# A change to a kernel

A Trainium2 kernel in Tile for eight cores. Each change is traced through the code before it is run; then its result is given, and at the end why.

## The inputs

From the reference program:

~~~python
kernel_name = 'mk_hybrid_d1_jaxref_r4_c8ff23'
~~~

The reference program's inputs, by name, type and shape, before any split over the cores:

~~~text
L0_attn_a_x: bfloat16 [2, 2048, 512]
L0_attn_a_conv_w: bfloat16 [3, 512, 384]
L0_attn_a_conv_b: bfloat16 [384]
L0_attn_a_wq: bfloat16 [128, 8, 64]
L0_attn_a_bq: bfloat16 [8, 64]
L0_attn_a_wk: bfloat16 [128, 8, 64]
L0_attn_a_bk: bfloat16 [8, 64]
L0_attn_a_wv: bfloat16 [128, 8, 64]
L0_attn_a_bv: bfloat16 [8, 64]
L0_attn_a_wo: bfloat16 [8, 64, 128]
L0_attn_a_bo: bfloat16 [128]
L0_attn_a_proj_w: bfloat16 [128, 512]
L0_attn_a_proj_b: bfloat16 [512]
L0_attn_b_Wq: bfloat16 [512, 512]
L0_attn_b_Wk: bfloat16 [512, 512]
L0_attn_b_Wv: bfloat16 [512, 512]
L0_attn_b_Wo: bfloat16 [512, 512]
L0_ffn_A: bfloat16 [8, 64, 512]
L0_ffn_B: bfloat16 [8, 512, 64]
L0_ffn_Wr: bfloat16 [8, 512]
L0_ffn_br: bfloat16 [8]
~~~

## The kernel

This version passes the check below.

~~~python
import math
from contextlib import ExitStack
import concourse.bass as bass
from concourse import mybir
BF = mybir.dt.bfloat16
F32 = mybir.dt.float32
U32 = mybir.dt.uint32
ALU = mybir.AluOpType
AF = mybir.ActivationFunctionType
AX = mybir.AxisListType.X
NCH = 4
SW = 194
def input_shard_spec():
    return {}
class Plan:
    LAG = 0.2
    def __init__(self):
        self.free = {"pe": 0.0, "act": 0.0, "dve": 0.0, "pool": 0.0}
        self.live = []
        self.now = self.end = 0.0
        self.last = self.entry = self.dry = None
    def charge(self, eng, cost):
        if self.dry is not None:
            self.dry.append(eng)
            return
        begin = max(self.now, self.free.get(eng, 0.0))
        self.free[eng] = self.end = begin + cost
    def probe(self, stream):
        first, self.dry = [], []
        for _ in stream:
            first.append(self.dry[0] if self.dry else None)
            self.dry = []
        first.append(self.dry[0] if self.dry else None)
        self.dry = None
        return first
    def start(self, at, *parts, rank=0, eng=None):
        def stream():
            for g in parts:
                self.entry.steps = None
                if callable(g):
                    g = g()
                if isinstance(g, tuple):
                    first, g = g
                    if first:
                        self.entry.steps = iter(first[1:] + [None])
                        self.entry.eng = first[0]
                    yield self.now
                if g is not None:
                    yield from g
        entry = Stream()
        entry.ready, entry.gen, entry.rank, entry.steps, entry.eng, entry.base = at, stream(), rank, None, eng, eng
        self.live.append(entry)
        return entry
    def after(self, *entries, lag=0.0):
        while any(e in self.live for e in entries):
            yield self.now + 0.3
        yield self.now + lag
    def begin(self, e):
        if e.eng is None:
            return e.ready
        if e.eng == "any":
            return max(e.ready, min(self.free["act"], self.free["dve"]))
        return max(e.ready, self.free[e.eng])
    def run(self, until=None):
        while self.live and (until is None or until in self.live):
            e = min(self.live, key=lambda e: (self.begin(e), e.rank))
            self.now = self.end = e.ready
            self.entry = e
            started = e.steps
            try:
                t = next(e.gen)
                e.ready = self.end + self.LAG if t is None else t
                if e.steps is None:
                    e.eng = e.base
                elif started is e.steps:
                    e.eng = next(e.steps, None)
            except StopIteration:
                self.live.remove(e)
class Stream:
    pass
class Metered:
    def __init__(self, plan, eng, key):
        self.plan, self.eng, self.key, self.last = plan, eng, key, None
    def __getattr__(self, name):
        f = getattr(self.eng, name)
        if name == "partition_id":
            return f
        def call(*args, **kw):
            p = self.plan
            if p.dry is not None:
                return p.charge(self.key, 0.0)
            if p.last is not self.key and p.end > p.now:
                p.now = p.end + p.LAG
            p.last = self.key
            o = args[0] if args else kw["out"]
            src = args[1] if len(args) > 1 and hasattr(args[1], "shape") else kw.get("in_", o)
            n = 1
            for d in (src if name == "tensor_reduce" else o).shape[1:]:
                n *= d
            if self.key == "pe":
                n = 128 if name == "transpose" else n
                c = max(n * 0.00048, 0.03)
            elif self.key == "act":
                c = 0.055 + 0.00084 * n
            elif self.key == "dve":
                fast = src.dtype == BF and name not in ("bn_stats", "copy_predicated")
                c = 0.07 + (0.00052 if fast else 0.00104) * n + (0.06 if n < 32 else 0.0)
            else:
                c = 0.5
            p.charge(self.key, c)
            return f(*args, **kw)
        return call
def kernel(tc, ins, outs):
    nc = tc.nc
    out = outs[0]
    plan = Plan()
    pe, act, dve, pool, sp = nc.tensor, nc.scalar, nc.vector, nc.gpsimd, nc.sync
    i = {k.replace("L0_", ""): v for k, v in ins.items()}
    x = i["attn_a_x"]
    cap = lambda *s: (slice(None),) * len(s)
    with ExitStack() as es:
        cst = es.enter_context(tc.sbuf_pool(name="cst", bufs=1))
        wk = es.enter_context(tc.sbuf_pool(name="wk", bufs=4))
        mix = es.enter_context(tc.sbuf_pool(name="mix", bufs=1))
        def T(name, shape, dt=BF):
            return cst.tile(shape, dt, name=name)
        def M(name, shape, kb, dt=BF, **kw):
            return mix.tile(shape, dt, name=name, offset=1024 * kb, **kw)
        act.preload_act_table_set("natural_log_exp_and_others")
        pid = sp.partition_id()
        b_id = pid // 4
        c_id = pid % 4
        x_all = M("x_all", [128, NCH, 512], 29)
        xv = x.rearrange("b (j c p) d -> b c p j d", j=4, c=4)[bass.ds(b_id, 1), bass.ds(c_id, 1)]
        xv = xv.rearrange("b c p j d -> (b c p) j d")
        sp.dma_start(out=x_all[:, 0:1, :], in_=xv[:, 0:1, :])
        cw = M("cw", [128, 3, 4, 384], 20)
        cwv = i["attn_a_conv_w"].rearrange("w (k p) m -> p w k m", p=128)
        for w in range(3):
            act.dma_start(out=cw[:, w], in_=cwv[:, w])
        xh = T("xh", [8, 512])
        xf = x.rearrange("b t d -> (b t) d")
        base = b_id * 2048 + c_id * 128
        sp.dma_start(out=xh[0:2, :], in_=xf[bass.ds((base + 4094) % 4096, 2), :])
        for j in range(1, NCH):
            sp.dma_start(out=xh[2 * j : 2 * j + 2, :], in_=xf[bass.ds(base + (512 * j - 2), 2), :])
        brow = T("brow", [13, 128])
        act.dma_start(out=brow[0:3, :], in_=i["attn_a_conv_b"].rearrange("(m p) -> m p", p=128))
        act.dma_start(out=brow[3:7, :], in_=i["attn_a_bq"].rearrange("(m h) k -> m (h k)", h=2))
        act.dma_start(out=brow[7:11, :], in_=i["attn_a_bv"].rearrange("(m h) k -> m (h k)", h=2))
        act.dma_start(out=brow[11:12, :], in_=i["attn_a_bo"].rearrange("(m p) -> m p", p=128))
        wqa, wka, wva = T("wqa", [128, 512]), T("wka", [128, 512]), T("wva", [128, 512])
        for t, n in ((wqa, "wq"), (wka, "wk"), (wva, "wv")):
            sp.dma_start(out=t[:], in_=i["attn_a_" + n].rearrange("d h k -> d (h k)"))
        sp.dma_start(out=x_all[:, 1:4, :], in_=xv[:, 1:4, :])
        woa = T("woa", [128, 4, 128])
        sp.dma_start(out=woa[:], in_=i["attn_a_wo"].rearrange("(m h) k o -> (h k) m o", h=2))
        pw = T("pw", [128, 512])
        sp.dma_start(out=pw[:], in_=i["attn_a_proj_w"][:, :])
        pb = T("pb", [128, 512])
        sp.dma_start(out=pb[:], in_=i["attn_a_proj_b"].rearrange("(o d) -> o d", o=1).partition_broadcast(128))
        brr = T("brr", [128, 8])
        sp.dma_start(out=brr[:], in_=i["ffn_br"].rearrange("(o d) -> o d", o=1).partition_broadcast(128))
        wr = T("wr", [8, 512])
        sp.dma_start(out=wr[:], in_=i["ffn_Wr"][:, :])
        araw = M("araw", [128, 4, 512], 16)
        sp.dma_start(out=araw[:], in_=i["ffn_A"].rearrange("(m e) r d -> (e r) m d", e=2))
        braw_in, braw = M("braw_in", [128, 8, 4, 64], 8), M("braw", [128, 4, 8, 64], 12)
        sp.dma_start(out=braw_in[:].rearrange("p e o r -> p e (o r)"), in_=i["ffn_B"].rearrange("e (p o) r -> p e (o r)", o=4))
        wqk, wqk_in = T("wqk", [128, 4, 8, 2, 64]), M("wqk_in", [128, 4, 2, 512], 0)
        sp.dma_start(out=wqk_in[:, :, 0, :], in_=i["attn_b_Wq"].rearrange("(k p) m -> p k m", p=128))
        sp.dma_start(out=wqk_in[:, :, 1, :], in_=i["attn_b_Wk"].rearrange("(k p) m -> p k m", p=128))
        wvb, wob = T("wvb", [128, 4, 512]), T("wob", [128, 4, 512])
        sp.dma_start(out=wvb[:], in_=i["attn_b_Wv"].rearrange("(k p) m -> p k m", p=128))
        sp.dma_start(out=wob[:], in_=i["attn_b_Wo"].rearrange("(k p) m -> p k m", p=128))
        idf = T("idf", [128, 128])
        dve.memset(idf[:], 0.0)
        pool.affine_select(out=idf[:], in_=idf[:], compare_op=ALU.not_equal, fill=1.0, base=0, pattern=[[-1, 128]], channel_multiplier=1)
        cmask = T("cmask", [128, 512])
        dve.memset(cmask[:], 0.0)
        pool.affine_select(out=cmask[:], in_=cmask[:], compare_op=ALU.is_ge, fill=-1e9, base=0, pattern=[[0, 4], [-1, 128]], channel_multiplier=1)
        eps, neghalf = T("eps", [128, 1], F32), T("neghalf", [128, 1], F32)
        dve.memset(neghalf[:], -0.5)
        dve.memset(eps[:], 1e-5)
        pool.tensor_copy(braw[:], braw_in[:].rearrange("p e o r -> p o e r"))
        for q in range(2):
            pool.tensor_copy(wqk[:, :, :, q, :], wqk_in[:, :, q, :].rearrange("p k (r d) -> p k r d", d=64))
        iota8 = T("iota8", [128, 8], F32)
        pool.iota(iota8[:], pattern=[[1, 8]], base=0, channel_multiplier=0, allow_small_or_imprecise_dtypes=True)
        one, fut = T("one", [128, 2, 128]), T("fut", [128, 2, 128])
        dve.memset(one[:], 1.0)
        pool.affine_select(out=fut[:], in_=one[:], compare_op=ALU.is_gt, fill=0.0, base=0, pattern=[[0, 2], [-1, 128]], channel_multiplier=1)
        hm = T("hm", [8, 8], F32)
        dve.memset(hm[:], 1.0)
        dve.memset(hm[0:2, 0:1], 0.0)
        dve.memset(hm[0:2, 4:5], 0.0)
        e_sel = T("e_sel", [128, 255])
        dve.memset(e_sel[:], 0.0)
        dve.memset(e_sel[:, 127:128], 1.0)
        send = [T(f"send{j}", [128, 8, SW]) for j in range(NCH)]
        recv = [T(f"recv{j}", [128, 8, SW]) for j in range(NCH)]
        crecv = [T(f"crecv{j}", [128, 8, 64]) for j in range(NCH)]
        orecv = [T(f"orecv{j}", [128, 8, 512]) for j in range(NCH)]
        vha = T("vha", [128, NCH, 8, 65])
        dve.memset(vha[:, :, :, 64:65], 1.0)
        for j in range(NCH):
            dve.memset(send[j][:, :, 128:SW].rearrange("p s (h v) -> p s h v", v=33)[:, :, :, 32:33], 1.0)
        xnT = M("xnT", [128, 4, NCH, 130], 33)
        x2 = [T(f"x2_{j}", [128, 512], F32) for j in range(NCH)]
        bias, biasb, bqs = T("bias", [128, 12], F32), T("biasb", [128, 12]), T("bqs", [128, 4], F32)
        pbx = M("pbx", [128, 512], 38, F32)
        AT, BS = T("AT", [128, 4, 512]), T("BS", [128, 4, 512])
        wrT = T("wrT", [128, 4, 8])
        qs = [T(f"qs{j}", [128, 512]) for j in range(NCH)]
        kp = [T(f"kp{j}", [128, 4, 512]) for j in range(NCH)]
        for j in range(NCH):
            pool.memset(kp[j][:].rearrange("p u t -> p (u t)").bitcast(U32), 0)
        shared = [t[:] for t in recv + crecv + orecv]
        cc = es.enter_context(tc.collective(replica_groups=[list(range(8))], shared_outs=shared, sems=12))
        psum = es.enter_context(tc.psum_pool(name="ps", bufs=1))
        pair = [psum.tile([128, 2, 512], F32, name=f"pair{n}") for n in range(4)]
        scr = [T(f"scr{j}", [128, 3, 1024]) for j in range(NCH)]
        tiny = [T(f"tiny{j}", [128, 256], F32) for j in range(NCH)]
        tiny_n = [0] * NCH
        def view(flat, shape, dt):
            n = 1
            for d in shape:
                n *= d
            if dt == BF and flat.dtype != BF:
                flat = flat.bitcast(BF)
            flat = flat[:, 0:n]
            if len(shape) == 1:
                return flat
            names = "abcd"[: len(shape)]
            return flat.rearrange(f"p ({' '.join(names)}) -> p {' '.join(names)}", **dict(zip(names, shape)))
        warm, late_phase = [False], [False]
        def keep_warm(bank, begin):
            if plan.dry is not None:
                return
            if not warm[0]:
                return
            n = min(int((begin - plan.free.get("pe", begin) - 0.1) / 0.131), 10)
            for _ in range(n):
                nc.tensor.matmul(bank[:, 0:256], lhsT=idf[:], rhs=cmask[:, 0:256], start=True, stop=True, skip_group_check=True)
        class Banks:
            def __init__(self, *banks, j=0):
                self.banks, self.n, self.j, self.m = banks, 0, j, 0
            def __call__(self, shape, dt=F32):
                b = self.banks[self.n % len(self.banks)]
                self.n += 1
                begin = plan.end + plan.LAG if plan.last != "pe" and plan.end > plan.now else plan.now
                keep_warm(pair[b // 2][:, b % 2, :], begin)
                return view(pair[b // 2][:, b % 2, :], shape[1:], dt)
            def sm(self, n, dt=F32):
                at = tiny_n[self.j]
                tiny_n[self.j] += n
                a = tiny[self.j][:, at : at + n]
                return a if dt == F32 else a.bitcast(dt)
            def sb(self, shape, dt=BF):
                self.m += 1
                return view(scr[self.j][:, self.m % 3, :], shape[1:], dt)
        def evac(o, i_):
            if plan.dry is not None:
                return plan.charge("any", 0.0)
            n = 1
            for d in o.shape[1:]:
                n *= d
            fast = i_.dtype == BF
            a = max(plan.free.get("act", 0), plan.now) + 0.055 + 0.00084 * n + (1.0 if late_phase[0] else 0.0)
            d = max(plan.free.get("dve", 0), plan.now) + 0.07 + (0.00052 if fast else 0.00104) * n
            (act.copy if a < d else dve.tensor_copy)(o, i_)
        pe, act, dve = Metered(plan, pe, "pe"), Metered(plan, act, "act"), Metered(plan, dve, "dve")
        mpool = Metered(plan, pool, "pool")
        def setup_bias(ps):
            tp = ps([128, 128], BF)
            pe.transpose(tp[:, 0:13], brow[:], idf[0:13, 0:13])
            dve.tensor_copy(bias[:], tp[:, 0:12])
            dve.tensor_copy(biasb[:], bias[:])
            yield
            pq = ps([128, 8])
            for m in range(4):
                pe.matmul(pq[:, m : m + 1], lhsT=wqa[:, m * 128 : (m + 1) * 128], rhs=biasb[:, 0:1], start=True, stop=True)
                pe.matmul(pq[:, 4 + m : 5 + m], lhsT=wva[:, m * 128 : (m + 1) * 128], rhs=biasb[:, 2:3], start=True, stop=True)
            yield
            dve.tensor_tensor(bqs[:], pq[:, 0:4], bias[:, 3:7], ALU.add)
            dve.tensor_scalar(bqs[:], bqs[:], 0.125, None, ALU.mult)
            dve.tensor_tensor(biasb[:, 7:11], pq[:, 4:8], bias[:, 7:11], ALU.add)
        def setup_pb(ps):
            po = ps([128, 1])
            for m in range(4):
                pe.matmul(po[:], lhsT=woa[:, m, :], rhs=biasb[:, 7 + m : 8 + m], start=(m == 0), stop=(m == 3))
            yield
            bob = ps.sb([128, 128])
            dve.tensor_scalar(bob[:], po[:].broadcast_to([128, 128]), bias[:, 11:12], None, ALU.add)
            yield
            pp = ps([128, 512])
            pe.matmul(pp[:], lhsT=bob[:], rhs=pw[:], start=True, stop=True)
            dve.tensor_tensor(pbx[:], pp[:], pb[:], ALU.add)
            for j in range(NCH):
                pool.tensor_tensor(x2[j][:], x_all[:, j, :], pbx[:], ALU.add)
        def setup_ffn(ps):
            for k2 in range(2):
                tp = ps([128, 2, 4, 128], BF)
                for k in range(2):
                    for m in range(4):
                        pe.transpose(tp[:, k, m, :], araw[:, m, (2 * k2 + k) * 128 : (2 * k2 + k + 1) * 128], idf[:])
                yield
                dve.tensor_copy(AT[:, 2 * k2 : 2 * k2 + 2, :], tp[:].rearrange("p k m n -> p k (m n)"))
            for m2 in range(2):
                tp = ps([128, 2, 4, 128], BF)
                for m in range(2):
                    for o in range(4):
                        mm = 2 * m2 + m
                        pe.transpose(tp[:, m, o, :], braw[:, o, 2 * mm : 2 * mm + 2, :].rearrange("p e r -> p (e r)"), idf[:])
                yield
                dve.tensor_copy(BS[:, 2 * m2 : 2 * m2 + 2, :].rearrange("p m (n o) -> p m o n", o=4), tp[:])
            tp = ps([128, 4, 8], BF)
            for k in range(4):
                pe.transpose(tp[:, k, :], wr[:, k * 128 : (k + 1) * 128], idf[0:8, 0:8])
            yield
            dve.tensor_copy(wrT[:], tp[:])
        def layernorm(src, ps, n=128, on_pool=False):
            st = ps.sm(6)
            mv = ps.sm(2)
            rs = ps.sm(2)
            xn = ps.sb([128, 512])
            dve.bn_stats(st[0:n], src)
            dve.bn_aggr(mv[0:n], st[0:n])
            if on_pool:
                dve.tensor_scalar(rs[0:n, 0:1], mv[0:n, 1:2], 1e-5, None, ALU.add)
            yield
            if on_pool:
                mpool.tensor_tensor(rs[0:n, 1:2], rs[0:n, 0:1], neghalf[0:n], ALU.pow)
            else:
                act.activation(rs[0:n, 0:1], mv[0:n, 1:2], AF.Ln, bias=eps[0:n], scale=1.0)
                act.activation(rs[0:n, 1:2], rs[0:n, 0:1], AF.Exp, scale=-0.5)
            yield
            dve.tensor_scalar(xn[0:n], src, mv[0:n, 0:1], rs[0:n, 1:2], ALU.subtract, ALU.mult)
            return xn
        def transpose512(src, dst, ps):
            tp = ps([128, 4, 128], BF)
            for k in range(4):
                pe.transpose(tp[:, k, :], src[:, k * 128 : (k + 1) * 128], idf[:])
            yield
            evac(dst, tp[:])
            yield
        def halo(ps):
            xn = yield from layernorm(xh[:], ps, 8)
            yield
            xm = ps.sb([128, 512])
            dpid = dve.partition_id()
            dve.tensor_scalar(xm[0:8], xn[0:8], hm[:, bass.ds(dpid, 1)], None, ALU.mult)
            tp = ps([128, 4, 8], BF)
            for k in range(4):
                pe.transpose(tp[:, k, :], xm[0:8, k * 128 : (k + 1) * 128], idf[0:8, 0:8])
            yield
            dve.tensor_copy(xnT[:, :, :, 0:2], tp[:].rearrange("p k (j t) -> p k j t", t=2))
        def stage_a_ln(j, ps):
            xn = yield from layernorm(x_all[:, j, :], ps)
            yield from transpose512(xn, xnT[:, :, j, 2:130], ps)
        def stage_a(j, ps):
            pc = ps([128, 3, 128])
            yield
            for m in range(3):
                for w in range(3):
                    for k in range(4):
                        pe.matmul(pc[:, m, :], lhsT=cw[:, w, k, m * 128 : (m + 1) * 128], rhs=xnT[:, k, j, w : w + 128], start=(w == 0 and k == 0), stop=(w == 2 and k == 3))
            yield
            qkvT = ps.sb([128, 3, 128])
            act.copy(qkvT[:], pc[:])
            qk = ps.sb([128, 8, 128])
            yield
            ph = [ps([128, 4, 128]) for q in range(2)]
            for q, wt in ((0, wqa), (1, wka)):
                for m in range(4):
                    pe.matmul(ph[q][:, m, :], lhsT=wt[:, m * 128 : (m + 1) * 128], rhs=qkvT[:, q, :], start=True, stop=True)
            yield
            dve.scalar_tensor_tensor(qk[:, 0:4, :], ph[0][:], 0.125, bqs[:].unsqueeze(2).broadcast_to([128, 4, 128]), ALU.mult, ALU.add)
            act.copy(qk[:, 4:8, :], ph[1][:])
            yield
            pv = ps([128, 512])
            pe.matmul(pv[:], lhsT=qkvT[:, 2, :], rhs=wva[:], start=True, stop=True)
            yield
            vh = vha[:, j]
            act.copy(vh[:, :, 0:64], pv[:].rearrange("p (h d) -> p h d", h=8))
            yield
            sc = [ps([128, 4, 128]) for r in range(2)]
            for r in range(2):
                pe.matmul(sc[r][:].rearrange("p m s -> p (m s)"), lhsT=idf[:], rhs=cmask[:], start=True, stop=False, skip_group_check=True)
            for m in range(4):
                for r in range(2):
                    pe.matmul(sc[r][:, m, :], lhsT=qk[64 * r : 64 * r + 64, m, :], rhs=qk[64 * r : 64 * r + 64, 4 + m, :], start=False, stop=True, skip_group_check=True)
            yield
            nm = ps.sm(8)
            p = ps.sb([128, 8, 128])
            for r in range(2):
                dve.tensor_reduce(nm[:, 4 * r : 4 * r + 4], sc[r][:], AX, ALU.max, negate=True)
            yield
            for h in range(8):
                act.activation(p[:, h, :], sc[h // 4][:, h % 4, :], AF.Exp, bias=nm[:, h : h + 1], scale=1.0)
            yield
            tp = ps([128, 8, 128], BF)
            for h in range(8):
                pe.transpose(tp[:, h, :], p[:, h, :], idf[:])
            yield
            pT = ps.sb([128, 8, 128])
            dve.tensor_copy(pT[:], tp[:])
            ctx = ps.sb([128, 4, 2, 64])
            yield
            cx = [ps([128, 4, 65]) for r in range(2)]
            for r in range(2):
                for m in range(4):
                    pe.matmul(cx[r][:, m, :], lhsT=pT[:, 4 * r + m, :], rhs=vh[:, 2 * m + r, :], start=True, stop=True, skip_group_check=True)
            yield
            for r in range(2):
                rc = ps.sm(4)
                dve.reciprocal(rc[:], cx[r][:, :, 64])
                dve.tensor_tensor(ctx[:, :, r, :], cx[r][:, :, 0:64], rc[:].unsqueeze(2).broadcast_to([128, 4, 64]), ALU.mult)
            yield
            tp = ps([128, 4, 128], BF)
            for m in range(4):
                pe.transpose(tp[:, m, :], ctx[:, m].rearrange("p r d -> p (r d)"), idf[:])
            yield
            cxT = ps.sb([128, 4, 128])
            dve.tensor_copy(cxT[:], tp[:])
            yield
            pm = ps([128, 128])
            for m in range(4):
                pe.matmul(pm[:], lhsT=woa[:, m, :], rhs=cxT[:, m, :], start=(m == 0), stop=(m == 3))
            yield
            mh = ps.sb([128, 128])
            act.copy(mh[:], pm[:])
            yield
            po = ps([128, 512])
            pe.matmul(po[:], lhsT=mh[:], rhs=pw[:], start=True, stop=True)
            yield
            dve.tensor_tensor(x2[j][:], po[:], x2[j][:], ALU.add)
            yield
        def ffn(src, dst, ps, on_pool=False):
            xn = yield from layernorm(src, ps, on_pool=on_pool)
            xT = ps.sb([128, 4, 128])
            yield from transpose512(xn, xT[:], ps)
            pl = ps([128, 8])
            for k in range(4):
                pe.matmul(pl[:], lhsT=xT[:, k, :], rhs=wrT[:, k, :], start=(k == 0), stop=(k == 3))
            lg = ps.sm(8)
            mx = ps.sm(8)
            ix = ps.sm(8, U32)
            yield
            dve.tensor_tensor(lg[:], pl[:], brr[:], ALU.add)
            ph = ps([128, 512])
            for k in range(4):
                pe.matmul(ph[:], lhsT=xT[:, k, :], rhs=AT[:, k, :], start=(k == 0), stop=(k == 3))
                if k == 1:
                    yield
            dve.max_with_indices(mx[:], ix[:], lg[:])
            sm = ps.sm(4)
            dve.tensor_copy(sm[:, 2:3], ix[:, 0:1])
            g = ps.sm(8)
            dve.tensor_scalar(g[:], iota8[:], sm[:, 2:3], None, ALU.is_equal)
            dve.tensor_scalar(sm[:, 0:1], mx[:, 0:1], -1.0, math.log(64.0), ALU.mult, ALU.add)
            ex = ps.sm(8)
            act.activation(ex[:], lg[:], AF.Exp, bias=sm[:, 0:1], scale=1.0, accum_out=sm[:, 1:2])
            yield
            hs = ps.sb([128, 8, 64])
            dve.tensor_tensor(hs[:], ph[:].rearrange("p (e r) -> p e r", e=8), g[:].unsqueeze(2).broadcast_to([128, 8, 64]), ALU.mult)
            yield
            hT = ps.sb([128, 4, 128])
            yield from transpose512(hs[:].rearrange("p e r -> p (e r)"), hT[:], ps)
            py = ps([128, 512])
            for k in range(4):
                pe.matmul(py[:], lhsT=hT[:, k, :], rhs=BS[:, k, :], start=(k == 0), stop=(k == 3))
                if k % 2:
                    yield
            dve.reciprocal(sm[:, 3:4], sm[:, 1:2])
            dve.scalar_tensor_tensor(dst, py[:], sm[:, 3:4], src, ALU.mult, ALU.add)
            yield
        def qkv(j, ps):
            xn = yield from layernorm(x2[j][:], ps)
            xT = ps.sb([128, 4, 128])
            yield from transpose512(xn, xT[:], ps)
            for r2 in range(2):
                yield
                ph = ps([128, 4, 128])
                for r in range(4):
                    for k in range(4):
                        pe.matmul(ph[:, r, :], lhsT=wqk[:, k, 4 * r2 + r].rearrange("p q d -> p (q d)"), rhs=xT[:, k, :], start=(k == 0), stop=(k == 3))
                yield
                evac(send[j][:, 4 * r2 : 4 * r2 + 4, 0:128], ph[:])
            pv = ps([128, 512])
            for k in range(4):
                pe.matmul(pv[:], lhsT=xT[:, k, :], rhs=wvb[:, k, :], start=(k == 0), stop=(k == 3))
            yield
            evac(send[j][:, :, 128:SW].rearrange("p s (h d) -> p s h d", h=2)[:, :, :, 0:32], pv[:].rearrange("p (s h d) -> p s h d", s=8, h=2))
        def exchange_qkv(j):
            n = cc.remote_dma_broadcast_einops(recv[j][:], send[j][:], remote_sem=cc.sems[j], rearrange="R p S f -> S p R f")
            cc.wait_inc(cc.sems[j], n, acquire=[recv[j][:]])
            for b in range(2):
                pool.tensor_copy(qs[j][64 * b : 64 * b + 64, :].rearrange("p (c t) -> p c t", c=4), recv[j][0:64, 4 * b : 4 * b + 4, 0:128])
                for h in range(2):
                    u = 2 * b + h
                    pool.tensor_copy(kp[j][32 * u : 32 * u + 32, u, :].rearrange("p (c t) -> p c t", c=4), recv[j][64 + 32 * h : 96 + 32 * h, 4 * b : 4 * b + 4, 0:128])
        TV = T("TV", [128, 2, 66])
        sfx = M("sfx", [128, 16, 128], 12)
        pool.memset(sfx[:], 1.0)
        pool.affine_select(out=sfx[:], in_=sfx[:], compare_op=ALU.is_gt, fill=0.0, base=0, pattern=[[-1, 16], [0, 128]], channel_multiplier=1)
        csend_all = M("csend_all", [128, NCH, 8, 64], 16)
        csend = [csend_all[:, j] for j in range(NCH)]
        osend_all = M("osend_all", [128, NCH, 512], 20)
        osend = [osend_all[:, j] for j in range(NCH)]
        ACC, MISC = 2, 3
        queue, ends, step, pairs = [], [], [0], [0]
        tiny_att = Banks(j=0)
        def scores(j, b, t):
            r = max(0, t - 4 * j)
            n = 512 - 128 * r
            s = pair[pairs[step[0] % len(pairs)]]
            step[0] += 1
            for h in range(2):
                pe.matmul(s[:, h, 0:n], lhsT=kp[t // 4][:, 2 * b + h, t % 4 * 128 : t % 4 * 128 + 128], rhs=qs[j][:, r * 128 : 512], start=True, stop=True)
            return s, r, n
        def weights(j, b, t, s, r, n):
            p = M("pt", [128, 2, 512], 0, bufs=6)
            plan.now = plan.end
            act.activation(p[:, :, 0:n], s[:, :, 0:n], AF.Exp, scale=2048.0**-0.5)
            ends.append(plan.end)
            if t >= 4 * j:
                dve.copy_predicated(p[:, :, 0:128], fut[:].bitcast(mybir.dt.uint16), one[:])
            queue.append((j, b, t, p, r))
        acc = [None]
        def values(j, b, t, p, r):
            if t == 0:
                acc[0] = Banks(ACC)([128, 4, 2, 33])
            for h in range(2):
                for q in range(r, 4):
                    pe.matmul(acc[0][:, q, h, :], lhsT=p[:, h, (q - r) * 128 : (q - r + 1) * 128], rhs=recv[t // 4][:, 4 * b + t % 4, 128 + 33 * h : 161 + 33 * h], start=(t == 0 and h == 0 and q == 0), stop=(t == 4 * j + q), skip_group_check=True)
            if t == 4 * j + 3:
                if j >= 2:
                    suffix(j, b, acc[0], False)
                    normalise(j, b, acc[0])
                else:
                    dve.tensor_copy(raw[j][b][:], acc[0])
        def suffix(j, b, a, first):
            for r in range(4):
                pe.matmul(a[:, r].rearrange("p h d -> p (h d)"), lhsT=sfx[:, 4 * j + r, :], rhs=TV[:, b, :], start=(first and r == 0), stop=True, skip_group_check=True)
        def normalise(j, b, a):
            rc = tiny_att.sm(8).rearrange("p (q h) -> p q h", h=2)
            dve.reciprocal(rc[:], a[:, :, :, 32])
            dve.tensor_tensor(csend[j][:, 4 * b : 4 * b + 4, :].rearrange("p c (h d) -> p c h d", h=2), a[:, :, :, 0:32], rc[:].unsqueeze(3).broadcast_to([128, 4, 2, 32]), ALU.mult)
        def late(j):
            for b in range(2):
                a = Banks(MISC)([128, 4, 2, 33])
                suffix(j, b, a, True)
                yield
                dve.tensor_tensor(raw[j][b][:], a[:], raw[j][b][:], ALU.add)
                normalise(j, b, raw[j][b][:])
        def attention(j, flush=False):
            for b in range(2):
                for t in range(4 * j + 4):
                    s, r, n = scores(j, b, t)
                    weights(j, b, t, s, r, n)
                    depth = len(pairs)
                    if len(queue) > depth:
                        plan.now = plan.end = max(plan.free["pe"], ends[-1 - depth] + plan.LAG)
                        if queue[0][2] > 0 or len(queue) > depth + 1 or depth < 3:
                            values(*queue.pop(0))
                            if len(queue) > depth:
                                values(*queue.pop(0))
                    yield (ends[-depth] if len(ends) >= depth else 0.0) + plan.LAG
            while flush and queue:
                plan.now = plan.end = ends[-len(queue)] + plan.LAG
                values(*queue.pop(0))
        def exchange(j):
            n = cc.remote_dma_broadcast_einops(crecv[j][:], csend[j], remote_sem=cc.sems[4 + j], rearrange="R p S f -> S p R f")
            cc.wait_inc(cc.sems[4 + j], n, acquire=[crecv[j][:]])
        def tail(j, ps, busy):
            late_phase[0] = busy
            cT = ps.sb([128, 4, 128])
            yield from transpose512(crecv[j][:].rearrange("p r f -> p (r f)"), cT[:], ps)
            po = ps([128, 512])
            for k in range(4):
                pe.matmul(po[:], lhsT=cT[:, k, :], rhs=wob[:, k, :], start=(k == 0), stop=(k == 3))
                if k % 2:
                    yield
            dve.tensor_tensor(x2[j][:], po[:], x2[j][:], ALU.add)
            yield
            yield from ffn(x2[j][:], osend[j], ps, busy)
            if plan.dry is None:
                finish(j)
        def finish(j):
            n = cc.remote_dma_broadcast_einops(orecv[j][:], osend[j], remote_sem=cc.sems[8 + j], repeat="R p f -> S p R f")
            cc.wait_inc(cc.sems[8 + j], n, acquire=[orecv[j][:]])
            ov = out.rearrange("b (j c p) d -> j p b c d", j=4, c=4)[j]
            for b in range(2):
                sp.dma_start(out=ov[:, b], in_=orecv[j][:, 4 * b : 4 * b + 4, :])
        def totals():
            ptv = Banks(MISC)([128, 2, 66])
            for t in range(16):
                pe.matmul(ptv[:], lhsT=e_sel[:, 127 - t : 255 - t], rhs=recv[t // 4][:].rearrange("p (b c) f -> p b c f", b=2)[:, :, t % 4, 128:SW], start=(t == 0), stop=(t == 15))
                if t % 8 == 7:
                    yield
            dve.tensor_copy(TV[:], ptv[:])
        def chain(j, ps):
            yield from stage_a_ln(j, ps)
            yield from stage_a(j, ps)
            yield from ffn(x2[j][:], x2[j][:], ps)
            yield from qkv(j, ps)
            if plan.dry is None:
                exchange_qkv(j)
        raw = [[M(f"raw{j}_{b}", [128, 4, 2, 33], 24 + 2 * (2 * j + b), F32) for b in range(2)] for j in range(2)]
        slots = [Banks(2 * j, 2 * j + 1, j=j) for j in range(NCH)]
        E = mybir.EngineType
        es.enter_context(tc.manual_schedule(engines={E.PE, E.Activation, E.DVE, E.Pool}))
        start, after, run = plan.start, plan.after, plan.run
        h_chain = plan.probe(chain(0, Banks(0, 1)))
        h_tail = plan.probe(tail(0, Banks(0, 1), True))
        tiny_n[0], late_phase[0] = 0, False
        c0 = start(16.0, (None, chain(0, slots[0])), rank=0)
        h0 = start(16.2, halo(slots[2]))
        s0 = start(16.5, setup_bias(slots[3]), setup_pb(slots[3]), setup_ffn(slots[3]))
        c1 = start(19.0, (None, chain(1, slots[1])), rank=1)
        c2 = start(20.0, after(h0), (None, chain(2, slots[2])), rank=2)
        c3 = start(21.0, after(s0), (None, chain(3, slots[3])), rank=3)
        start(0, after(c2), lambda: pairs.append(2))
        start(0, after(c3), lambda: pairs.append(3))
        a1 = start(30.0, after(c0, c1, c2, lag=3.5), attention(0), attention(1), rank=9, eng="pe")
        x1 = start(30.0, after(c1, c3, lag=3.5), totals())
        a2 = start(30.0, after(a1, c2, x1), attention(2), rank=9, eng="pe")
        l1 = start(30.0, after(a1, x1, lag=2.5), late(0), lambda: exchange(0), late(1), lambda: exchange(1))
        t0 = start(30.0, after(l1, lag=3.0), (h_tail, tail(0, Banks(MISC, j=0), True)))
        t1 = start(30.0, after(t0), (h_tail, tail(1, Banks(MISC, j=1), True)))
        a3 = start(30.0, after(a2, x1), attention(3, True), rank=9, eng="pe")
        x2_ = start(30.0, after(a2, lag=3.0), lambda: exchange(2))
        t2 = start(30.0, after(x2_, t1, lag=3.0), (h_tail, tail(2, Banks(MISC, j=2), True)))
        x3 = start(30.0, after(a3, lag=0.7), lambda: exchange(3))
        t3 = start(30.0, after(x3, lag=3.0), (h_tail, tail(3, Banks(4, 5, j=3), False)))
        for nm in "c0 c1 c2 c3 a1 x1 l1 a2 t0 t1 a3 t2 t3".split():
            if nm in locals():
                run(locals()[nm]); print("PLAN", nm, round(plan.now,1), {k: round(v,1) for k, v in plan.free.items()})
        run(); print("PLAN end", plan.end)
~~~

## The check

Each version is built for the chip and then run in the instruction-level simulator with its race detector on. The run must end, and the outputs must be finite and agree with the reference within bounds. A version can fail by a data race, a semaphore race, a deadlock, NaN or inf, wrong values, a read of memory that it has not written, or a refusal by the build. The simulator fills memory that was never written with NaN and refuses most reads of bytes that still belong to an earlier tile. Tile gives a tile its slot at its first write; tiles of one tag take their slots in the order in which the code first writes them, while other ready work may be reordered; a deadlock over slots is found when the kernel is built.

## Change 1, to the kernel above

~~~diff
--- before.py
+++ after.py
@@ -9,6 +9,7 @@
 AF = mybir.ActivationFunctionType
 AX = mybir.AxisListType.X
 NCH = 4
+LIMIT = 60.0
 SW = 194
 def input_shard_spec():
     return {}
@@ -125,7 +126,7 @@
         def T(name, shape, dt=BF):
             return cst.tile(shape, dt, name=name)
         def M(name, shape, kb, dt=BF, **kw):
-            return mix.tile(shape, dt, name=name, offset=1024 * kb, **kw)
+            return mix.tile(shape, dt, name=name, offset=int(1024 * kb), **kw)
         act.preload_act_table_set("natural_log_exp_and_others")
         pid = sp.partition_id()
         b_id = pid // 4
@@ -149,7 +150,7 @@
         act.dma_start(out=brow[3:7, :], in_=i["attn_a_bq"].rearrange("(m h) k -> m (h k)", h=2))
         act.dma_start(out=brow[7:11, :], in_=i["attn_a_bv"].rearrange("(m h) k -> m (h k)", h=2))
         act.dma_start(out=brow[11:12, :], in_=i["attn_a_bo"].rearrange("(m p) -> m p", p=128))
-        wqa, wka, wva = T("wqa", [128, 512]), T("wka", [128, 512]), T("wva", [128, 512])
+        wqa, wka, wva = (M("wqa" if n == 0 else "wka" if n == 1 else "wva", [128, 512], 54 + n) for n in range(3))
         for t, n in ((wqa, "wq"), (wka, "wk"), (wva, "wv")):
             sp.dma_start(out=t[:], in_=i["attn_a_" + n].rearrange("d h k -> d (h k)"))
         sp.dma_start(out=x_all[:, 1:4, :], in_=xv[:, 1:4, :])
@@ -167,7 +168,7 @@
         sp.dma_start(out=araw[:], in_=i["ffn_A"].rearrange("(m e) r d -> (e r) m d", e=2))
         braw_in, braw = M("braw_in", [128, 8, 4, 64], 8), M("braw", [128, 4, 8, 64], 12)
         sp.dma_start(out=braw_in[:].rearrange("p e o r -> p e (o r)"), in_=i["ffn_B"].rearrange("e (p o) r -> p e (o r)", o=4))
-        wqk, wqk_in = T("wqk", [128, 4, 8, 2, 64]), M("wqk_in", [128, 4, 2, 512], 0)
+        wqk, wqk_in = M("wqk", [128, 4, 8, 2, 64], 41.25), M("wqk_in", [128, 4, 2, 512], 0)
         sp.dma_start(out=wqk_in[:, :, 0, :], in_=i["attn_b_Wq"].rearrange("(k p) m -> p k m", p=128))
         sp.dma_start(out=wqk_in[:, :, 1, :], in_=i["attn_b_Wk"].rearrange("(k p) m -> p k m", p=128))
         wvb, wob = T("wvb", [128, 4, 512]), T("wob", [128, 4, 512])
@@ -201,17 +202,17 @@
         recv = [T(f"recv{j}", [128, 8, SW]) for j in range(NCH)]
         crecv = [T(f"crecv{j}", [128, 8, 64]) for j in range(NCH)]
         orecv = [T(f"orecv{j}", [128, 8, 512]) for j in range(NCH)]
-        vha = T("vha", [128, NCH, 8, 65])
+        vha = M("vha", [128, NCH, 8, 65], 49.25)
         dve.memset(vha[:, :, :, 64:65], 1.0)
         for j in range(NCH):
             dve.memset(send[j][:, :, 128:SW].rearrange("p s (h v) -> p s h v", v=33)[:, :, :, 32:33], 1.0)
         xnT = M("xnT", [128, 4, NCH, 130], 33)
         x2 = [T(f"x2_{j}", [128, 512], F32) for j in range(NCH)]
         bias, biasb, bqs = T("bias", [128, 12], F32), T("biasb", [128, 12]), T("bqs", [128, 4], F32)
-        pbx = M("pbx", [128, 512], 38, F32)
+        pbx = M("pbx", [128, 512], 37.25, F32)
         AT, BS = T("AT", [128, 4, 512]), T("BS", [128, 4, 512])
         wrT = T("wrT", [128, 4, 8])
-        qs = [T(f"qs{j}", [128, 512]) for j in range(NCH)]
+        qs = T("qs", [128, NCH, 512])
         kp = [T(f"kp{j}", [128, 4, 512]) for j in range(NCH)]
         for j in range(NCH):
             pool.memset(kp[j][:].rearrange("p u t -> p (u t)").bitcast(U32), 0)
@@ -492,14 +493,33 @@
                 pe.matmul(pv[:], lhsT=xT[:, k, :], rhs=wvb[:, k, :], start=(k == 0), stop=(k == 3))
             yield
             evac(send[j][:, :, 128:SW].rearrange("p s (h d) -> p s h d", h=2)[:, :, :, 0:32], pv[:].rearrange("p (s h d) -> p s h d", s=8, h=2))
+        nrm = T("nrm", [128, 2, 4], F32)
+        def norms(j):
+            pn = Banks(MISC)([128, 8, 4])
+            for r in range(8):
+                pe.matmul(pn[:, r, :], lhsT=sq[j][:, r, :], rhs=ind[:], start=True, stop=True, skip_group_check=True)
+            yield
+            new = nrm[:] if j == 0 else guard_s.sm(8).rearrange("p (b g) -> p b g", b=2)
+            dve.tensor_reduce(new, pn[:].rearrange("p (b c) g -> p b g c", b=2), AX, ALU.max)
+            if j > 0:
+                dve.tensor_tensor(nrm[:], nrm[:], new, ALU.max)
         def exchange_qkv(j):
             n = cc.remote_dma_broadcast_einops(recv[j][:], send[j][:], remote_sem=cc.sems[j], rearrange="R p S f -> S p R f")
             cc.wait_inc(cc.sems[j], n, acquire=[recv[j][:]])
             for b in range(2):
-                pool.tensor_copy(qs[j][64 * b : 64 * b + 64, :].rearrange("p (c t) -> p c t", c=4), recv[j][0:64, 4 * b : 4 * b + 4, 0:128])
+                pool.tensor_copy(qs[64 * b : 64 * b + 64, j, :].rearrange("p (c t) -> p c t", c=4), recv[j][0:64, 4 * b : 4 * b + 4, 0:128])
                 for h in range(2):
                     u = 2 * b + h
                     pool.tensor_copy(kp[j][32 * u : 32 * u + 32, u, :].rearrange("p (c t) -> p c t", c=4), recv[j][64 + 32 * h : 96 + 32 * h, 4 * b : 4 * b + 4, 0:128])
+            pool.tensor_tensor(sq[j], recv[j][:, :, 0:128], recv[j][:, :, 0:128], ALU.mult)
+        ACC, MISC = 2, 3
+        guard_s = Banks(j=1)
+        sq = [send[j][:, :, 0:128] for j in range(NCH)]
+        ind = T("ind", [128, 4])
+        dve.memset(ind[:], 0.0)
+        for g in range(4):
+            dve.memset(ind[32 * g : 32 * g + 32, g : g + 1], 1.0)
+        unsafe, unsafe_i = T("unsafe", [128, 1]), T("unsafe_i", [1, 1], mybir.dt.int32)
         TV = T("TV", [128, 2, 66])
         sfx = M("sfx", [128, 16, 128], 12)
         pool.memset(sfx[:], 1.0)
@@ -508,7 +528,6 @@
         csend = [csend_all[:, j] for j in range(NCH)]
         osend_all = M("osend_all", [128, NCH, 512], 20)
         osend = [osend_all[:, j] for j in range(NCH)]
-        ACC, MISC = 2, 3
         queue, ends, step, pairs = [], [], [0], [0]
         tiny_att = Banks(j=0)
         def scores(j, b, t):
@@ -517,7 +536,7 @@
             s = pair[pairs[step[0] % len(pairs)]]
             step[0] += 1
             for h in range(2):
-                pe.matmul(s[:, h, 0:n], lhsT=kp[t // 4][:, 2 * b + h, t % 4 * 128 : t % 4 * 128 + 128], rhs=qs[j][:, r * 128 : 512], start=True, stop=True)
+                pe.matmul(s[:, h, 0:n], lhsT=kp[t // 4][:, 2 * b + h, t % 4 * 128 : t % 4 * 128 + 128], rhs=qs[:, j, r * 128 : 512], start=True, stop=True)
             return s, r, n
         def weights(j, b, t, s, r, n):
             p = M("pt", [128, 2, 512], 0, bufs=6)
@@ -570,7 +589,62 @@
             while flush and queue:
                 plan.now = plan.end = ends[-len(queue)] + plan.LAG
                 values(*queue.pop(0))
+        def guard():
+            m2 = guard_s.sm(2)
+            dve.tensor_reduce(m2, nrm[:].rearrange("p b (g h) -> p g b h", g=2), mybir.AxisListType.XY, ALU.max)
+            mb = T("guard_mb", [128, 2])
+            dve.tensor_copy(mb[:], m2)
+            yield
+            pr = Banks(MISC)([128, 2, 128])
+            for g in range(2):
+                pe.matmul(pr[0:1, g, :], lhsT=mb[:, g : g + 1], rhs=idf[:], start=True, stop=True, skip_group_check=True)
+            yield
+            m1 = guard_s.sm(4)
+            dve.tensor_reduce(m1[0:1, 0:2], pr[0:1], AX, ALU.max)
+            dve.tensor_tensor(m1[0:1, 2:3], m1[0:1, 0:1], m1[0:1, 1:2], ALU.mult)
+            dve.tensor_scalar(m1[0:1, 3:4], m1[0:1, 2:3], LIMIT * LIMIT * 2048.0, None, ALU.is_le)
+            bad = T("guard_bad", [1, 1])
+            dve.tensor_scalar(bad[:], m1[0:1, 3:4], -1.0, 1.0, ALU.mult, ALU.add)
+            dve.tensor_copy(unsafe_i[:], bad[:])
+            yield
+            pu = Banks(MISC)([128, 1])
+            pe.matmul(pu[:], lhsT=ones[:], rhs=bad[:], start=True, stop=True)
+            yield
+            dve.tensor_copy(unsafe[:], pu[:])
+        def merge(j):
+            for b in range(2):
+                o = csend[j][:, 4 * b : 4 * b + 4, :]
+                dve.copy_predicated(o, unsafe[:].bitcast(mybir.dt.uint16).unsqueeze(2).broadcast_to([128, 4, 64]), slow[:, 4 * j : 4 * j + 4, b, :])
+        def guarded():
+            flag = nc.values_load(unsafe_i[0:1, 0:1], min_val=0, max_val=1)
+            scale = 2048.0**-0.5
+            with tc.If(flag > 0):
+                nc.vector.memset(step1[:], 1.0)
+                nc.gpsimd.affine_select(out=step1[:], in_=step1[:], compare_op=ALU.is_ge, fill=0.0, base=1920, pattern=[[-1, 3968]], channel_multiplier=1)
+                with tc.For_i(0, 16, 1) as tile:
+                    for u in range(4):
+                        b, h = u // 2, u % 2
+                        for j in range(NCH):
+                            ps = pair[0 if j < 2 else 2][:, j % 2, :]
+                            nc.tensor.matmul(ps, lhsT=qs[:].rearrange("p j t -> p (j t)")[:, bass.ds(tile * 128, 128)], rhs=kp[j][:, u, :], start=True, stop=True)
+                            nc.vector.tensor_tensor(sl_s[:, j * 512 : (j + 1) * 512], ps, step1[:, bass.ds(tile * -128 + (1920 + 512 * j), 512)], ALU.mult)
+                        nc.vector.tensor_reduce(sl_m[:, 0:1], sl_s[:], AX, ALU.max, negate=True)
+                        nc.vector.tensor_scalar(sl_m[:, 1:2], sl_m[:, 0:1], scale, None, ALU.mult)
+                        nc.scalar.activation(sl_p[:], sl_s[:], AF.Exp, bias=sl_m[:, 1:2], scale=scale)
+                        for g in range(2):
+                            pt = view(pair[3][:, g, :], (8, 128), BF)
+                            for t in range(8):
+                                nc.tensor.transpose(pt[:, t, :], sl_p[:, (8 * g + t) * 128 : (8 * g + t + 1) * 128], idf[:])
+                            nc.vector.tensor_copy(sl_t[:, 8 * g : 8 * g + 8, :], pt)
+                        po = pair[1][:, 1, 0:33]
+                        for t in range(16):
+                            nc.tensor.matmul(po, lhsT=sl_t[:, t, :], rhs=recv[t // 4][:, 4 * b + t % 4, 128 + 33 * h : 161 + 33 * h], start=(t == 0), stop=(t == 15))
+                        nc.vector.reciprocal(sl_m[:, 2:3], po[:, 32:33])
+                        nc.vector.tensor_scalar(slow[:, bass.ds(tile, 1), b, 32 * h : 32 * h + 32], po[:, 0:32].unsqueeze(1), sl_m[:, 2:3], None, ALU.mult)
+        def clear_slow():
+            pool.memset(slow[:].rearrange("p t b d -> p (t b d)").bitcast(U32), 0)
         def exchange(j):
+            merge(j)
             n = cc.remote_dma_broadcast_einops(crecv[j][:], csend[j], remote_sem=cc.sems[4 + j], rearrange="R p S f -> S p R f")
             cc.wait_inc(cc.sems[4 + j], n, acquire=[crecv[j][:]])
         def tail(j, ps, busy):
@@ -607,8 +681,13 @@
             yield from qkv(j, ps)
             if plan.dry is None:
                 exchange_qkv(j)
-        raw = [[M(f"raw{j}_{b}", [128, 4, 2, 33], 24 + 2 * (2 * j + b), F32) for b in range(2)] for j in range(2)]
+        ones = T("ones", [1, 128])
+        dve.memset(ones[:], 1.0)
+        step1 = M("step1", [128, 3968], 41.25)
+        sl_s, sl_p, sl_t, sl_m = M("sl_s", [128, 2048], 49.25, F32), M("sl_p", [128, 2048], 29), M("sl_t", [128, 16, 128], 33), T("sl_m", [128, 4], F32)
+        raw = [[M(f"raw{j}_{b}", [128, 4, 2, 33], 24 + 1.25 * (2 * j + b), F32) for b in range(2)] for j in range(2)]
         slots = [Banks(2 * j, 2 * j + 1, j=j) for j in range(NCH)]
+        slow = M("slow", [128, 16, 2, 64], 37.25)
         E = mybir.EngineType
         es.enter_context(tc.manual_schedule(engines={E.PE, E.Activation, E.DVE, E.Pool}))
         start, after, run = plan.start, plan.after, plan.run
@@ -624,7 +703,7 @@
         start(0, after(c2), lambda: pairs.append(2))
         start(0, after(c3), lambda: pairs.append(3))
         a1 = start(30.0, after(c0, c1, c2, lag=3.5), attention(0), attention(1), rank=9, eng="pe")
-        x1 = start(30.0, after(c1, c3, lag=3.5), totals())
+        x1 = start(30.0, after(c1, c3, lag=3.5), clear_slow, totals(), norms(0), norms(1), norms(2), norms(3), guard(), guarded)
         a2 = start(30.0, after(a1, c2, x1), attention(2), rank=9, eng="pe")
         l1 = start(30.0, after(a1, x1, lag=2.5), late(0), lambda: exchange(0), late(1), lambda: exchange(1))
         t0 = start(30.0, after(l1, lag=3.0), (h_tail, tail(0, Banks(MISC, j=0), True)))
~~~

### Trace

1. Hunks, in order.
- `LIMIT = 60.0`; `M` takes a fractional kb through `int(...)`.
- `wqa/wka/wva` move to `mix` at 54, 55, 56; `wqk` to 41.25; `vha` to 49.25; `pbx` from 38 to 37.25.
- `qs` becomes one tile `[128, NCH, 512]`.
- New `nrm`, `norms(j)` (bank MISC=3, `tiny[1]`); `exchange_qkv` adds a Pool square of `recv[j]` into `send[j][:, :, 0:128]`.
- New `ind`, `unsafe`, `unsafe_i`; `ACC, MISC` move up; `scores` reads `qs[:, j, ...]`.
- New `guard`, `merge`, `guarded` (an If holding a For_i), `clear_slow`; `exchange` calls `merge`.
- New `ones`, `step1`, `sl_*`, `slow`; `raw` spacing 1.25; `x1` gains the new parts.

2. `mix` map in bytes. `cw` 20480+9216=29696; `x_all` 29696..33792; `xnT` 33792+4160=37952; `pbx` 38144..40192; `wqk` 42240..50432; `vha` 50432+4160=54592; `wqa` 55296 up to `wva` end 58368. No two early tiles meet. Later ones: `slow` 38144..42240 over `pbx`; `step1` 42240+7936=50176 over `wqk`; `sl_s` 50432..58624 over `vha` and the three weights; `sl_p` over `x_all`; `sl_t` 33792..37888 over `xnT`; `raw` at 24576, 25856, 27136, 28416, each 1056, ending at 29472, over `cw`. All disjoint among themselves.

3. Does any old tile get touched after its successor is written? `clear_slow` runs first in `x1`, after c1 and c3. c3 itself follows s0, so `pbx` has had its last readers (`pool.tensor_tensor(x2[j][:], x_all..., pbx[:]...)`). `step1` and `sl_*` are written in `guarded`, after `norms(0..3)`. Those need `sq[j]` from every chain's end, just as `totals()` already needed every `recv[j]`. `x1` names only c1 and c3, so c0 and c2 rest on the plan: both start earlier than c3, and `x1` has the same gate as before. Nothing later takes bytes from the new tiles. Closed.

4. Space. `cst` after the change: `orecv` 32768, `scr` 24576, `kp` 16384, `send` and `recv` 12416 each, `x2` 8192, and `wvb, wob, AT, BS, qs, crecv, tiny` 4096 each make 135424; the remaining small tiles are about 9.3 KB, giving about 144.7 KB. With `mix` 58624 the total is about 203400 against about 212,800 usable. It fits by over 9 KB.

5. The square. `pool.tensor_tensor(sq[j], recv..., recv..., ALU.mult)` writes `send[j]`, which the preceding `remote_dma_broadcast_einops(recv[j][:], send[j][:], ...)` reads. `cc.wait_inc(cc.sems[j], n, ...)` proves that incoming data landed, not that this core's outgoing read has ended. Can the write overtake the read? By `wait_inc` alone, yes. However `send[j][:]` is an ordinary tile operand of a traced DMA, and the language tracks WAR by tile access and makes all semaphores, so the Pool write waits for the send. The printed lines show no bypass; only the landing side needs `acquire=`. This rests on the send's read being traced, and it is the main residual doubt. Operands are all SBUF, legal for GpSimd.

6. `norms`, j=0: eight matmuls, `lhsT=sq[j][:, r, :]` [128,128], `rhs=ind[:]` [128,4], into columns 4r..4r+3 of bank 3, each `start=True`. A later start clears bits, not data (the Trainium skill, PSUM), and none accumulates. `ind` is zeroed, then one column per 32 partitions is set, giving q heads 0,1 and k heads 2,3. The reduce goes `p (b c) g -> p b g c` to [128,2,4]. j=0 writes `nrm`; j=1..3 write a fresh 8 columns and take the max. `tiny[1]`: chain 10+16+54+10=90, tail 54, guard 24+2+4=30, total 174 of 256. Closed.

7. `guard`. The reduce over XY of [128,2,2,2] gives [128,2]. `pr[0:1, g, :]` is 1x128 from `mb` (K=128, M=1) and `idf`. `m1[0:1,...]` writes columns 0..3 before reading each. `is_le` against 3600·2048 gives 1 when safe; `bad`=1−that. `unsafe_i` int32 and `unsafe` through `ones` (K=1) to 128 partitions. `ones` is a closure name set before any `run`. Each DVE operation has at most one PSUM input.

8. Is bank 3 shared at that time? c1 owned banks 2 and 3 and has ended; `late` and the tails start after `x1`. `attention` accumulates in bank 2, and `po = pair[1][:, 1, 0:33]` is bank 3. `guarded` also takes `pair[0]`, `pair[2]`, `pair[3]`. Attention emits `scores` and the reading `weights` within one generator step, so no unread scores straddle the block. c2 and c3 have ended. Closed.

9. `guarded` indices. `step1` window starts at 1920−128·tile+512j: tile 0, j 3 gives 3456..3968, exactly the width; tile 7, j 0 gives 1024; tile 15, j 0 gives 0. The select keeps p+1920−i≥0, hence key ≤ query. Future scores become 0, weight exp(0), matching `fut/one` and `suffix`. `qs` flattened at tile·128 gives j=tile//4, c=tile%4, matching `slow[:, 4*j:4*j+4]`. `po` accumulates 16 matmuls alone in bank 3. `pt` is 8·128 bf16=2 KiB, one bank. No Pool operand is in PSUM.

10. Control flow. The engines listed in `manual_schedule` reach the If in their emitted order; inside there is no collective or remote wait, so cores with different flags cannot block each other. All four `exchange_qkv` come before it and every `exchange` after. Unseen: whether the builder takes an If with a loop inside `manual_schedule`; no printed line forbids it.

11. `merge`. Bytes of `slow` are all zeroed by `clear_slow` (2048 bf16 as 1024 U32), so a skipped block leaves no unwritten read. Shapes are [128,4,64] three times; the mask is bf16 bits, 0x3F80 or 0. `csend` is complete: `normalise` precedes `exchange` through `late` for j=0,1 and through `values` for j=2,3, with a3 flushed. `exchange(0..3)` all follow `x1`. For ordinary inputs the flag is 0 and the values are unchanged; otherwise the slow path computes the same softmax.

12. New memsets of `ind` and `ones` go through `Metered` `dve`: `args[1]` has no `shape`, so `src` falls to `o`. Only small plan times shift.

13. Weighing: no certain fault was met. The riskiest new access is the Pool write into `send[j]` behind its own send, closed by tracked reads of a traced operand in `remote_dma_broadcast_einops(recv[j][:], send[j][:], ...)`. If that tracking failed, the fault would be a data race; second comes a build refusal around the If. The forecast is a pass.

Verdict before the run: it passes the check (chance of passing: 69 in 100).

### Result

The version passed the check.

## Why change 1 passed

A near version deadlocked:

~~~text
concourse.bass_interp.DeadlockException: Deadlock detected!
Tile step1_260 (needed by I-1511, InstMemset from kernel.py::622) is waiting for a slot of tag 'offset=41984 bytes=7936 bufs=1 align_bytes=32' of pool 'mix' (bufs=1); live tiles on the bytes of that tag's free slots: slow_269.
If tiles on the same bytes must be live at the same time, give one of them other bytes, for example with offset= or a larger ring window.
Core 0, ins I-1512, InstTensorScalarAffineSelect from kernel.py::623 deadlocked waiting for instruction I-1511, InstMemset from kernel.py::622 to complete in instruction I-1512
[cut]
~~~

From that version to this one:

~~~diff
--- before.py
+++ after.py
@@ -169,5 +169,5 @@
         braw_in, braw = M("braw_in", [128, 8, 4, 64], 8), M("braw", [128, 4, 8, 64], 12)
         sp.dma_start(out=braw_in[:].rearrange("p e o r -> p e (o r)"), in_=i["ffn_B"].rearrange("e (p o) r -> p e (o r)", o=4))
-        wqk, wqk_in = M("wqk", [128, 4, 8, 2, 64], 41), M("wqk_in", [128, 4, 2, 512], 0)
+        wqk, wqk_in = M("wqk", [128, 4, 8, 2, 64], 41.25), M("wqk_in", [128, 4, 2, 512], 0)
         sp.dma_start(out=wqk_in[:, :, 0, :], in_=i["attn_b_Wq"].rearrange("(k p) m -> p k m", p=128))
         sp.dma_start(out=wqk_in[:, :, 1, :], in_=i["attn_b_Wk"].rearrange("(k p) m -> p k m", p=128))
@@ -203,5 +203,5 @@
         crecv = [T(f"crecv{j}", [128, 8, 64]) for j in range(NCH)]
         orecv = [T(f"orecv{j}", [128, 8, 512]) for j in range(NCH)]
-        vha = M("vha", [128, NCH, 8, 65], 49)
+        vha = M("vha", [128, NCH, 8, 65], 49.25)
         dve.memset(vha[:, :, :, 64:65], 1.0)
         for j in range(NCH):
@@ -684,6 +684,6 @@
         ones = T("ones", [1, 128])
         dve.memset(ones[:], 1.0)
-        step1 = M("step1", [128, 3968], 41)
-        sl_s, sl_p, sl_t, sl_m = M("sl_s", [128, 2048], 49, F32), M("sl_p", [128, 2048], 29), M("sl_t", [128, 16, 128], 33), T("sl_m", [128, 4], F32)
+        step1 = M("step1", [128, 3968], 41.25)
+        sl_s, sl_p, sl_t, sl_m = M("sl_s", [128, 2048], 49.25, F32), M("sl_p", [128, 2048], 29), M("sl_t", [128, 16, 128], 33), T("sl_m", [128, 4], F32)
         raw = [[M(f"raw{j}_{b}", [128, 4, 2, 33], 24 + 1.25 * (2 * j + b), F32) for b in range(2)] for j in range(2)]
         slots = [Banks(2 * j, 2 * j + 1, j=j) for j in range(NCH)]
~~~

The easiest place to break was the byte map of tiles that are live together in `mix`. `slow` starts at 37.25 KiB, byte 38144, and holds 16·2·64 bf16, 4096 bytes, so it ends at 42240. `clear_slow` writes it first. Its last reader is `merge(3)`, inside the last `exchange`. `guarded` writes `step1` between those two points and also writes `slow` inside the loop, so both must hold bytes at once.

`step1 = M("step1", [128, 3968], 41.25)` starts at exactly 42240 and ends at 50176, below `sl_s` at 50432.

The near version had `41`, byte 41984, so the last 256 bytes of `slow` lay under `step1`. The message says this: tag `offset=41984 bytes=7936`, live tile `slow_269`. I-1511, the memset of `step1`, waited for a release that comes only after later code has run, and I-1512 waited for I-1511. The rule, from the message, is that tiles on the same bytes cannot be live together. It was found at build, so nothing reached a chip.

Moving `wqk` to 42240 makes it end at 50432, which is why `vha` moves to 49.25. Those two tiles are not in the message.

The trace in hindsight. The forecast was right. Step 2 decided it: it places `slow` at 38144..42240 and `step1` from 42240 and finds the later tiles disjoint, though it does not say that the zero-byte margin guards against a slot deadlock.

Steps 3, 8 and 10 rest partly on a guess: "c0 and c2 rest on the plan". `x1` names only c1 and c3. Step 5 rests on the builder tracing the read of `send`, and step 10 on the builder taking an If with a loop under `manual_schedule`. The pass settles both for build and simulator. Whether the If body ran is not printed, so the slow path's values count as not run.

To carry over. When tiles are placed by hand with `offset=`, compute start and end bytes for every pair that must be live at the same time, and check that the two share no byte, even 256.
